# A change to a kernel

A Trainium2 kernel in raw Bass. Each change is traced through the code before it is run; then its result is given, and at the end why.

## The inputs

From the reference program:

~~~python
kernel_name = 'mk_xattn_ffn_d1_seqx_r2_876ec2'
~~~

The reference program's inputs, by name, type and shape:

~~~text
x: float32 [4, 1024, 512]
ctx_1024: float32 [4, 2048, 512]
mask_BxS_bf1: bool [4, 1024]
L0_xattn_W_q: float32 [512, 512]
L0_xattn_W_k: float32 [512, 512]
L0_xattn_W_v: float32 [512, 512]
L0_xattn_W_o: float32 [512, 512]
L0_ffn_rhs: float32 [512, 512]
~~~

## The kernel

This version passes the check below. Parts that the changes do not touch are left out, as marked.

~~~python
import math
from contextlib import ExitStack
import concourse.bass as bass
from concourse import mybir
F32, F32R, BF16, U8, I32 = mybir.dt.float32, mybir.dt.float32r, mybir.dt.bfloat16, mybir.dt.uint8, mybir.dt.int32
ALU, ACT, AX = mybir.AluOpType, mybir.ActivationFunctionType, mybir.AxisListType
B, SQ, SK, D, H = 4, 1024, 2048, 512, 16
DH = D // H
G = 4
P = 128
KC = D // P
QB = 512
KT = SK // P
STEPS = 2 * KT
LAG = 2
RING = 4
CTX_HALF = 256
ROWS = 256
EPS = 1e-5
ROUND = 1.5 * 2 ** 23
CLIP = 50.0
SAFE_NORMS = 0.96 * CLIP * CLIP * DH
CREDIT = 1
THIRDS = 3
BOTH = {
# ... lines 26 to 37 left out
ALONE = {
# ... lines 39 to 47 left out
PIECES = "KVXQOTFN"
SOON = "KQN"
STAGE_C = ("O", "T", "F", "next_orows", "load_xr", "quant", "whole")
DIRECT = (3, 8)
class Segment:
    def __init__(self, a, b, c, prev, more, batches, parts, direct=(), last_a=False):
        self.a, self.b, self.c = a, b, c
        self.prev = prev
        self.last_a = last_a
        self.more = more
        self.batches, self.parts = batches, parts
        self.n = (batches[1] - batches[0]) * (parts[1] - parts[0])
        self.plan = BOTH if b else ALONE
        assert all(kt < KT - RING for kt in direct)
        self.direct = direct
        self.added = [kt for kt in range(KT) if kt not in direct]
        self.adds = len(self.added) - 1
    def at(self, slot):
        return [p for p in self.plan.get(slot, []) if (self.c if p[0] in STAGE_C else self.a)]
    def pieces(self, slot):
        return [p for p in self.at(slot) if p[0] in PIECES]
    def tiles(self):
        out = []
        for slot in range(STEPS):
            for p in self.pieces(slot):
                if p[0] not in "VO" or p[-1] == 0:
                    out.append(p[:-1] if p[0] in "VO" else p)
        return out
    def nth(self, *tile):
        return self.tiles().index(tile) + 1
    def adds_to(self, kt):
        return max(self.added.index(kt), 1) if kt in self.added else None
SEGMENTS = [
# ... lines 81 to 92 left out
FIRST_B, FIRST_C = (min(s for s, g in enumerate(SEGMENTS) if on(g)) for on in (lambda g: g.b, lambda g: g.c))
for before, segment in zip(SEGMENTS, SEGMENTS[1:]):
    segment.direct_before = before.direct
    assert segment.n == 1 or not segment.prev or segment.direct == before.direct
STAGED = 12
COUNTS = {
# ... lines 99 to 120 left out
    def __init__(self, sems, s, it):
        self.sems, self.it, self.s = sems, it, s
        self.seg = SEGMENTS[s] if s < len(SEGMENTS) else None
    def per(self, name, seg):
        if callable(COUNTS[name]):
            return COUNTS[name](seg)
        a, b, c = COUNTS[name]
        return a * seg.a + b * seg.b + c * seg.c
    def wait_alone(self, eng, name, k):
        self.wait(eng, name, k)
        eng.sem_inc(self.sems["waits_alone"], 1)
    def wait(self, eng, name, k):
        base = CREDIT + sum(self.per(name, g) * g.n for g in SEGMENTS[:self.s]) + k
        if self.seg is None or self.seg.n == 1:
            if base >= 1:
                eng.wait_ge(self.sems[name], base)
            return
        per = self.per(name, self.seg)
        assert base >= 1, (name, k, self.s)
        eng.wait_ge(self.sems[name], self.it * per + base if per else base)
def program(nc, x, ctxT, mask, wqT, wkT, wvT, woT, rhsT, out):
    es = ExitStack()
    with es:
        def sb(name, shape, dt=F32):
            return es.enter_context(nc.sbuf_tensor(name, shape, dt))
        def pb(name, shape, dt=F32):
            return es.enter_context(nc.psum_tensor(name, shape, dt))
        def sem(name):
            return es.enter_context(nc.semaphore(name))
        k_parts = nc.dram_tensor("k_parts", (B * G, 2, P, SK), F32).ap()
        q_parts = nc.dram_tensor("q_parts", (B * G, 2, P, SQ), F32).ap()
        v_parts = nc.dram_tensor("v_parts", (B * G, P, KT, P), F32).ap()
        o_parts = nc.dram_tensor("o_parts", (B * G, 2, P, SQ), F32).ap()
        recip_row = nc.dram_tensor("recip_row", (G, QB), F32).ap()
# ... lines 155 to 168 left out
        probs = sb("probs", [P, RING, G, QB])
# ... lines 170 to 211 left out
        def stage_of(seg, n):
            hi, lo, bufs = (stage_hi, stage_lo, 2) if seg.b else (stages_alone[:, 0], stages_alone[:, 1], 4)
            return hi[:, n % bufs, :], lo[:, n % bufs, :], n % bufs, n // bufs
        def squares_of(seg, n):
            at = v_stage[:, :] if seg.b else alone[:, 3 * D:4 * D] if n == 0 else probs[:, 0, n, :]
            return at.bitcast(BF16).rearrange("p (m t) -> p m t", m=KC)
        class Buffers:
            def __init__(self, seg, t):
                self.raw, self.hi, self.lo, self.x_in = raw, ctx_hi, ctx_lo, x_in[:, :]
                if not seg.b:
                    if t == 1:
                        self.raw = alone[:, 0:KC * CTX_HALF].rearrange("p (k t) -> p k t", k=KC)
                        self.hi, self.lo = split_alone[:, 0], split_alone[:, 1]
                        self.x_in = alone[:, 2 * D:3 * D]
# ... lines 226 to 232 left out
        w_loaded = {w: sem(f"w{w}_loaded") for w in "kvqo"}
        w_hi_done, w_done = sem("w_hi_done"), sem("w_done")
        rhs_loaded, mask_loaded, mask_done = sem("rhs_loaded"), sem("mask_loaded"), sem("mask_done")
        rhs_chain, rhs8_ready, rhs_tiles, rhs_copied = sem("rhs_chain"), sem("rhs8_ready"), sem("rhs_tiles"), sem("rhs_copied")
        const_made, diag_ready, scale_full, scale_copied = sem("const_made"), sem("diag_ready"), sem("scale_full"), sem("scale_copied")
        block = es.enter_context(nc.Block())
        NCONST = 6
        def runs(eng, body, between):
            for s, seg in enumerate(SEGMENTS):
                if s in (FIRST_B, FIRST_C):
                    between(Counter(sems, s, 0))
                if seg.n == 1:
                    body(seg, Counter(sems, s, 0), 0)
                else:
                    with eng.Fori(0, seg.n) as it:
                        body(seg, Counter(sems, s, it), it)
        TAIL = SQ // P
# ... lines 250 to 262 left out
        def load_rows(sp, c):
            for part in range(2):
                sp.dma_start(t_rows[c % 2][part][:, :, :].bitcast(F32),
                             o_parts[(B - 1) * G:B * G, part, :, c * ROWS:(c + 1) * ROWS].rearrange("g p t -> p g t")) \
                    .then_inc(ts[f"rows_loaded{c}"], 16)
        def load_residuals(sp, ct, half):
            if half == 0:
                ct.wait_alone(sp, "step_summed", -LAG)
                ct.wait_alone(sp, "add_done", -1)
            sp.dma_start(t_x[:, half * 4:half * 4 + 4, :], x[first_tile + half * 4:first_tile + half * 4 + 4, :, :].rearrange("t p d -> p t d")) \
                .then_inc(ts[f"x_loaded{half}"], 16)
        def last_rows_sync(sp):
            t_start.wait_alone(sp, "o_stored", 0)
            for c in range(G // 2, G):
                sp.wait_ge(ts["o_full"], 2 * (c - 1))
                load_rows(sp, c)
            for t in range(TAIL):
                sp.wait_ge(ts["y_added"], t + 1)
                sp.dma_start(out[first_tile + t, :, :], t_n[:, t, :]).then_inc(ts["y_stored"], 16)
            sp.wait_ge(ts["y_stored"], 16 * TAIL)
            t_start.wait_alone(sp, "y_stored", 0)
        def last_rows_tensor(pe, three_passes):
            t_start.wait(pe, "exp_done", 0)
            def project(t):
                if t % 2 == 0:
                    pe.wait_ge(ts[f"rows_loaded{t // 2}"], 32)
                if t >= 4:
                    pe.wait_ge(ts["x1_done"], t - 3)
                hi, lo = t_rows[t // 2 % 2]
                rows = slice(t % 2 * P, (t % 2 + 1) * P)
                three_passes(scores[:, t % 4, :], (lambda kc: hi[:, kc, rows], lambda kc: lo[:, kc, rows]),
                             (lambda kc: w_hi["o"][:, kc, :], lambda kc: w_lo["o"][:, kc, :]), None).then_inc(ts["o_full"], 1)
            def transpose(t):
                pe.wait_ge(ts["q8_ready"], t + 1)
                if t >= 2:
                    pe.wait_ge(ts["qT_copied"], t - 1)
                for kc in range(KC):
                    last = nc.tensor.transpose(tile[:, t % 2, 0:QB // 2].bitcast(BF16)[:, kc * P:(kc + 1) * P],
                                               t_q8[:, t, kc * P:(kc + 1) * P], ident_bf[:, :])
                last.then_inc(ts["t_full"], 1)
            def feed_forward(t):
                pe.wait_ge(ts["qT_copied"], t + 1)
                if t >= 2:
                    pe.wait_ge(ts["y_scaled"], t - 1)
                elif t == 0:
                    t_start.wait(pe, "sums_copied", 0)
                for kc in range(KC):
                    last = nc.tensor.matmul((wsum, dsum)[t % 2][:, :], t_qT[:, t, kc, :], rhs_q[:, kc, :],
                                            start=(kc == 0), stop=(kc == KC - 1))
                last.then_inc(ts["f_full"], 1)
            for t in range(TAIL + 2):
                if t < TAIL:
                    project(t)
                if t >= 2:
                    transpose(t - 2)
                    feed_forward(t - 2)
        def last_rows_scalar(act):
            def apply(t):
                act.wait_ge(ts["shifted"], t + 1)
                nc.scalar.activation(t_n[:, t, :], t_x[:, t, :], ACT.Identity, bias=t_var[:, t:t + 1], scale=t_rstd[:, t:t + 1]) \
                    .then_inc(ts["applied"], 1)
            def whole(t):
                act.wait_ge(ts["rounded"], t + 1)
                nc.scalar.activation(t_q8[:, t, :], t_n[:, t, :], ACT.Copy, bias=-ROUND).then_inc(ts["q8_ready"], 1)
            def copy(t):
                act.wait_ge(ts["t_full"], t + 1)
                nc.scalar.copy(t_qT[:, t, :, :], tile[:, t % 2, 0:QB // 2].bitcast(BF16).rearrange("p (k t) -> p k t", k=KC)) \
                    .then_inc(ts["qT_copied"], 1)
# ... lines 331 to 336 left out
            def link(ins):
                nonlocal chain
                chain += 1
                ins.then_inc(ts["chain"], 1)
                dve.wait_ge(ts["chain"], chain)
            def residual(t):
                dve.wait_ge(ts[f"x_loaded{t // 4}"], 16)
                dve.wait_ge(ts["o_full"], t + 1)
                nc.vector.scalar_tensor_tensor(t_x[:, t, :], scores[:, t % 4, :], mask_f[:, first_tile + t:first_tile + t + 1],
                                               t_x[:, t, :], ALU.mult, ALU.add).then_inc(ts["x1_done"], 1)
                dve.wait_ge(ts["x1_done"], t + 1)
                link(nc.vector.bn_stats(t_stats[:, t, :], t_x[:, t, :]))
                link(nc.vector.bn_aggr(t_mean_var[:, t, :], t_stats[:, t, :]))
                nc.vector.tensor_scalar(t_var[:, t:t + 1], t_mean_var[:, t, 1:2], EPS, None, ALU.add).then_inc(ts["var_ready"], 1)
            def shift(t):
                dve.wait_ge(ts["rstd_ready"], t + 1)
                nc.vector.tensor_scalar(t_var[:, t:t + 1], t_rstd[:, t:t + 1], t_mean_var[:, t, 0:1], -1.0, ALU.mult, ALU.mult) \
                    .then_inc(ts["shifted"], 1)
            def quantise(t):
                dve.wait_ge(ts["applied"], t + 1)
                link(nc.vector.tensor_reduce(t_amax[:, t:t + 1], t_n[:, t, :], AX.X, ALU.max, apply_absolute_value=True))
                link(nc.vector.tensor_scalar(t_scale[:, t:t + 1], t_amax[:, t:t + 1], 1e-12, 1.0 / 127.0, ALU.max, ALU.mult))
                link(nc.vector.reciprocal(t_inv[:, t:t + 1], t_scale[:, t:t + 1]))
                nc.vector.tensor_scalar(t_n[:, t, :], t_n[:, t, :], t_inv[:, t:t + 1], ROUND, ALU.mult, ALU.add).then_inc(ts["rounded"], 1)
            def scale(t):
                dve.wait_ge(ts["f_full"], t + 1)
                nc.vector.scalar_tensor_tensor(t_n[:, t, :], (wsum, dsum)[t % 2][:, :], t_scale[:, t:t + 1], rhs_scale[:, :],
                                               ALU.mult, ALU.mult).then_inc(ts["y_scaled"], 1)
# ... lines 365 to 373 left out
            def power(t):
                pool.wait_ge(ts["var_ready"], t + 1)
                nc.gpsimd.tensor_tensor(t_rstd[:, t:t + 1], t_var[:, t:t + 1], minus_half[:, :], ALU.pow).then_inc(ts["rstd_ready"], 1)
            def add(t):
                pool.wait_ge(ts["y_scaled"], t + 1)
                nc.gpsimd.tensor_tensor(t_n[:, t, :], t_n[:, t, :], t_x[:, t, :], ALU.add).then_inc(ts["y_added"], 1)
# ... lines 380 to 387 left out
        def _(sp):
# ... lines 389 to 394 left out
            def load_last():
                sp.dma_start(rhs_raw[:, :, :], rhsT).then_inc(rhs_loaded, 16)
                sp.dma_start(mask_u8[:, :], mask).then_inc(mask_loaded, 16)
            def load_k(c, j, quarter):
                src = k_parts[bass.ds(j, 1), :, :, quarter * 4 * P:(quarter + 1) * 4 * P]
                for part in range(2):
                    for twice in range(2):
                        at = 64 * twice + 32 * part
                        sp.dma_start(k_stack[at:at + DH, quarter, :, :].bitcast(F32),
                                     src[:, part].rearrange("o (h d) t -> d (o h) t", d=DH)).then_inc(sems[f"k_loaded{quarter}"], 16)
            def load_v(j, quarter):
                sp.dma_start(v_sb[:, 4 * quarter:4 * quarter + 4, :],
                             v_parts[bass.ds(j, 1), :, 4 * quarter:4 * quarter + 4, :].rearrange("o p t n -> p (o t) n")) \
                    .then_inc(sems[f"v_loaded{quarter}"], 16)
            def load_q(j, qb):
                src = q_parts[bass.ds(j, 1), :, :, qb * QB:(qb + 1) * QB]
                for r in range(4):
                    sp.dma_start(q_stack[DH * r:DH * r + DH, qb, :, :].bitcast(F32),
                                 src[:, r // 2].rearrange("o (h d) t -> d (o h) t", d=DH)).then_inc(sems[f"q_loaded{qb}"], 16)
            def load_raw(dst, rows, half):
                sp.dma_start(dst, ctxT[bass.ds(rows, 1), :, :, half * CTX_HALF:(half + 1) * CTX_HALF].rearrange("o p k t -> p (o k) t")) \
                    .then_inc(sems["raw_loaded"], 16)
            def load_orows(b, c):
                for part, dst in ((0, row_hi), (1, row_lo)):
                    sp.dma_start(dst[:, :, :].bitcast(F32),
                                 o_parts[bass.ds((b - 1) * G, G), part, :, bass.ds(c * ROWS, ROWS)].rearrange("g p t -> p g t")) \
                        .then_inc(sems["orows_loaded"], 16)
            def iteration(seg, ct, b, c):
# ... lines 423 to 425 left out
                for slot in range(STEPS):
                    for p in seg.at(slot):
                        kind, t = p[0], p[-1]
                        if kind == "load_raw" and not (t == 2 and seg.last_a):
                            ct.wait_alone(sp, "ctx_split", t if seg.b else t - 1)
                            load_raw(Buffers(seg, t).raw[:, :, :], j + G + t // 2, t % 2)
                        elif kind == "next_orows":
                            ct.wait_alone(sp, "tile_full", seg.nth("Q", 3) if seg.a else seg.nth("O", 1))
                            ct.wait_alone(sp, "o_stored", 32)
                            if not seg.more:
                                for n in range(G // 2):
                                    load_rows(sp, n)
                                continue
                            load_orows(*((b + 1, 0) if isinstance(c, int) and c == G - 1 else (b, c + 1)))
                        elif kind == "load_xr":
                            ct.wait_alone(sp, "y_added", t)
                            sp.dma_start(xr[:, :], x[bass.ds((j - G) * 2 + t, 1), :, :].rearrange("o p d -> p (o d)")) \
                                .then_inc(sems["xr_loaded"], 16)
                        elif kind == "bound":
                            ct.wait_alone(sp, "bound_ready", 1)
                            sp.dma_start(safe_row[:, :], safe[:, :]).then_inc(sems["bound_gathered"], 16)
                        elif kind == "load_x" and not (t == 2 and seg.last_a):
                            ct.wait_alone(sp, "tile_full", seg.nth("X", t - 1) if seg.b else 0 if t == 1 else seg.nth("X", 0))
                            sp.dma_start(Buffers(seg, t).x_in, x[bass.ds((j + G) * 2 + t, 1), :, :].rearrange("o p d -> p (o d)")) \
                                .then_inc(sems["x_loaded"], 16)
                    if seg is SEGMENTS[FIRST_B - 1] and slot in (3, 5, 7, 9):
                        if slot == 3:
                            for n in [f"{part}_stored{n}" for part in ("hi", "lo") for n in range(4)]:
                                ct.wait_alone(sp, n, 0)
                            load_q(0, 0)
                        else:
                            load_k(ct, 0, (slot - 5) // 2)
                    if slot == 0 and seg.b:
                        for n in [f"{part}_stored{n}" for part in ("hi", "lo") for n in range(4)] + ["v_stored"]:
                            ct.wait_alone(sp, n, 0)
                        ct.wait_alone(sp, "scores_full", 0)
                        load_k(ct, j, 3)
                        load_q(j, 1)
                    if slot == 2 and seg.b:
                        ct.wait_alone(sp, "step_summed", 0)
                        load_v(j, 3)
                    if seg.b and seg.more:
                        if slot == 17:
                            ct.wait_alone(sp, "scores_full", 2 * KT)
# ... lines 470 to 477 left out
                    for first, k, on in ((0, 0, seg.prev), (KT, 1, seg.b)):
                        if not on:
                            continue
                        if slot == first + 2:
                            ct.wait_alone(sp, "denoms_copied", k)
                            sp.dma_start(den_c[:, :], denoms[0:P:DH, :]).then_inc(sems["denoms_spread"], 16)
                        if slot == first + 3 and not (seg.b or seg.c):
                            load_residuals(sp, ct, 1)
                        if slot == first + 5:
# ... lines 487 to 492 left out
                        if slot == first + 10:
                            ct.wait_alone(sp, "attn_split", k)
                            jo = j + k - 1 if k == 0 else j
                            qo = (1 - k) * QB
                            for part, src in ((0, o_hi[:, :].bitcast(F32)), (1, sums[:, :])):
                                sp.dma_start(o_parts[bass.ds(jo, 1), part, :, qo:qo + QB].rearrange("o p t -> (o p) t"), src) \
                                    .then_inc(sems["o_stored"], 16)
                    for p in seg.pieces(slot):
                        kind = p[0]
                        if kind in "KQX":
                            seen_hi += 1
                        if kind in "KQ":
                            if kind == "K":
                                m, dst, width, at = p[2], k_parts, CTX_HALF, c * 2 * CTX_HALF + p[1] * CTX_HALF
                            else:
                                m, dst, width, at = p[1], q_parts, ROWS, c * ROWS
                            hi, lo, s, _ = stage_of(seg, stage)
                            for part, ready, src, n in ((0, "hi_done", hi, f"hi_stored{s}"), (1, "lo_done", lo, f"lo_stored{s}")):
                                ct.wait_alone(sp, ready, seen_hi)
                                sp.dma_start(dst[bass.ds((b + 1) * G + m, 1), part, :, bass.ds(at, width)].rearrange("o p t -> (o p) t"),
                                             src.bitcast(F32)).then_inc(sems[n], 16)
                            stage += 1
                        if kind == "V" and p[3] == THIRDS - 1:
                            n_tile["V"] += 1
                            ct.wait_alone(sp, "v_copied", n_tile["V"])
                            sp.dma_start(v_parts[bass.ds((b + 1) * G, G), :, bass.ds(c * 4 + p[1] * 2 + p[2], 1), :].rearrange("g p o n -> p g (o n)"),
                                         v_stage[:, :].rearrange("p (g n) -> p g n", g=G)).then_inc(sems["v_stored"], 16)
                        if kind == "F":
                            ct.wait_alone(sp, "y_added", p[1] + 1)
                            sp.dma_start(out[bass.ds((j - G) * 2 + p[1], 1), :, :].rearrange("o p d -> p (o d)"), normed[:, :]) \
                                .then_inc(sems["y_stored"], 16)
            for s, seg in enumerate(SEGMENTS):
                if s == 0:
                    load_last()
                    Counter(sems, 0, 0).wait_alone(sp, "ctx_split", 1)
                if s == len(SEGMENTS) - 1:
                    load_residuals(sp, Counter(sems, s, 0), 0)
                if s == FIRST_B:
                    first = Counter(sems, s, 0)
                    first.wait_alone(sp, "v_stored", -64)
                    first.wait_alone(sp, "tile_full", 0)
                    for quarter in range(3):
                        load_v(0, quarter)
                if s == FIRST_C:
                    first = Counter(sems, s, 0)
                    sp.wait_ge(rhs_tiles, KC)
                    first.wait_alone(sp, "tile_full", 0)
                    first.wait_alone(sp, "o_stored", -32)
                    load_orows(seg.batches[0], 0)
                (b0, b1), (c0, c1) = seg.batches, seg.parts
                if seg.n == 1:
                    iteration(seg, Counter(sems, s, 0), b0, c0)
                elif seg.c and c1 == G:
                    for c in range(c0, c1):
                        iteration(seg, Counter(sems, s, c - c0), b0, c)
                else:
                    with sp.Fori(c0, c1) as c:
                        iteration(seg, Counter(sems, s, c - c0 if c0 else c), b0, c)
            last_rows_sync(sp)
        @block.tensor
        def _(pe):
            pe.wait_ge(const_made, NCONST)
            def three_passes(dst, stat, mov, third):
                (sh, sl), (mh, ml) = stat, mov
                todo = [(kc, s, m) for kc in range(KC) for s, m in ((sh, mh), (sl, mh), (sh, ml))]
                size = len(todo) // THIRDS
                lo, hi = (0, len(todo)) if third is None else (third * size, (third + 1) * size)
                for n in range(lo, hi):
                    kc, s, m = todo[n]
                    last = nc.tensor.matmul(dst, s(kc), m(kc), start=(n == 0), stop=(n == len(todo) - 1))
                return last
            def body(seg, ct, it):
                tiles = seg.tiles()
                evac = []
                lo = v = o = t = f = nrm = 0
                for x_ in tiles:
                    if x_[0] in "KXQ":
                        lo += 1
                        evac.append(("lo_done", lo))
                    elif x_[0] == "V":
                        v += 1
                        evac.append(("v_copied", v))
                    elif x_[0] == "O":
                        o += 1
                        evac.append(("x1_done", o))
                    elif x_[0] == "T":
                        t += 1
                        evac.append(("qT_copied", t))
                    elif x_[0] == "F":
                        f += 1
                        evac.append(("y_scaled", f))
                    else:
                        nrm += 1
                        evac.append(("norms_read", nrm))
                lo_x1 = [n + 1 for n, x_ in enumerate([y for y in tiles if y[0] in "KXQ"]) if x_ == ("X", 1)]
                e = sq = 0
                def scores_of(n, pair):
                    qb, kt = divmod(n, KT)
                    if pair == 0 and kt == 0:
                        ct.wait(pe, f"q_loaded{qb}", 64)
                    if pair == 0 and qb == 0 and kt % 4 == 0:
                        ct.wait(pe, f"k_loaded{kt // 4}", 64)
                    ct.wait(pe, "exp_done", 2 * n + pair - 1)
                    for h in (2 * pair, 2 * pair + 1):
                        last = nc.tensor.matmul(scores[:, h, :], k_stack[:, kt // 4, h, (kt % 4) * P:(kt % 4 + 1) * P],
                                                q_stack[:, qb, h, :], start=True, stop=True)
                    last.then_inc(sems["scores_full"], 1)
                def sums_of(n, pair):
                    qb, kt = divmod(n % STEPS, KT)
                    if pair == 0 and kt == 0:
                        ct.wait(pe, "sums_copied", 2 * (n // STEPS) + qb)
                    if pair == 0 and qb == 0 and kt % 4 == 0:
                        ct.wait(pe, f"v_loaded{kt // 4}", 16)
                    ct.wait(pe, "probs_ready", 2 * n + pair + 1)
                    for h in (2 * pair, 2 * pair + 1):
                        last = nc.tensor.matmul(wsum[DH * h:DH * h + DH, :], v_sb[:, kt, DH * h:DH * h + DH],
                                                probs[:, n % RING, h, :], start=(kt == 0), stop=(kt == KT - 1))
                    if pair == 0:
                        return
                    if kt in seg.direct:
                        for h in range(G):
                            last = nc.tensor.matmul(dsum[DH * h:DH * h + DH, :], ones[:, :], probs[:, n % RING, h, :],
                                                    start=(kt == seg.direct[0]), stop=False)
                    last.then_inc(sems["step_summed"], 1)
                    if kt == KT - 1:
                        ct.wait(pe, "add_done", 2 * seg.adds * (2 * (n // STEPS) + qb + 1))
                        for h in range(G):
                            last = nc.tensor.matmul(dsum[DH * h:DH * h + DH, :], ones[:, :], acc[:, h, :],
                                                    start=not (seg.direct_before if n < 0 else seg.direct), stop=True)
                        last.then_inc(sems["acc_summed"], 1)
                for slot in range(STEPS):
                    summing = seg.prev and slot < LAG or seg.b and slot >= LAG
                    for pair in range(2):
                        if seg.b:
                            scores_of(slot, pair)
                    for p in seg.pieces(slot):
                        kind = p[0]
                        opening = kind not in "VO" or p[-1] == 0
                        if opening:
                            if e < 2:
                                for n in ("v_copied", "lo_done", "y_scaled", "qT_copied", "norms_read"):
                                    ct.wait(pe, n, 0)
                            else:
                                ct.wait(pe, *evac[e - 2])
                            e += 1
                        bank = (e - 1) % 2
                        full = kind not in "VO" or p[-1] == THIRDS - 1
                        third = None if kind not in "VO" else p[-1]
                        ctx = Buffers(seg, p[1])
                        if ct.s == 0 and kind in "KVQ" and p[1] == 0 and opening:
                            pe.wait_ge(w_done, "KVQ".index(kind) + 1)
                        if kind == "K":
                            _, hf, m = p
                            ct.wait(pe, "ctx_split", hf + 1)
                            cols = slice(m * P, (m + 1) * P)
                            last = three_passes(tile[:, bank, 0:CTX_HALF],
                                                (lambda kc: w_hi["k"][:, kc, cols], lambda kc: w_lo["k"][:, kc, cols]),
                                                (lambda kc: ctx.hi[:, kc, :], lambda kc: ctx.lo[:, kc, :]), third)
                        elif kind == "V":
                            _, hf, t_, _h = p
                            ct.wait(pe, "ctx_split", hf + 1)
                            rows = slice(t_ * P, (t_ + 1) * P)
                            last = three_passes(tile[:, bank, :],
                                                (lambda kc: ctx.hi[:, kc, rows], lambda kc: ctx.lo[:, kc, rows]),
                                                (lambda kc: w_hi["v"][:, kc, :], lambda kc: w_lo["v"][:, kc, :]), third)
                        elif kind == "X":
                            ct.wait(pe, "xn_ready", p[1] + 1)
                            for kc in range(KC):
                                last = nc.tensor.transpose(tile[:, bank, kc * P:(kc + 1) * P], ctx.x_in[:, kc * P:(kc + 1) * P], ident[:, :])
                        elif kind == "Q":
                            m = p[1]
                            ct.wait(pe, "lo_done", lo_x1[0])
                            cols = slice(m * P, (m + 1) * P)
                            last = three_passes(tile[:, bank, 0:ROWS],
                                                (lambda kc: w_hi["q"][:, kc, cols], lambda kc: w_lo["q"][:, kc, cols]),
                                                (lambda kc: row_hi[:, kc, :], lambda kc: row_lo[:, kc, :]), third)
                        elif kind == "O":
                            ct.wait(pe, "orows_loaded", 32)
                            rows = slice(p[1] * P, (p[1] + 1) * P)
                            last = three_passes(tile[:, bank, :],
                                                (lambda kc: row_hi[:, kc, rows], lambda kc: row_lo[:, kc, rows]),
                                                (lambda kc: w_hi["o"][:, kc, :], lambda kc: w_lo["o"][:, kc, :]), third)
                        elif kind == "T":
                            ct.wait(pe, "q8_ready", p[1] + 1)
                            for kc in range(KC):
                                last = nc.tensor.transpose(tile[:, bank, 0:QB // 2].bitcast(BF16)[:, kc * P:(kc + 1) * P],
                                                           q8[:, kc * P:(kc + 1) * P], ident_bf[:, :])
                        elif kind == "N":
                            sq += KC
                            ct.wait(pe, "squared", sq)
                            for m in range(KC):
                                last = nc.tensor.matmul(tile[0:H, bank, 0:ROWS], head_sum[:, m, :], squares_of(seg, p[1])[:, m, :],
                                                        start=(m == 0), stop=(m == KC - 1))
                        else:
                            ct.wait(pe, "qT_copied", p[1] + 1)
                            for kc in range(KC):
                                last = nc.tensor.matmul(tile[:, bank, :], qT[:, kc, :], rhs_q[:, kc, :],
                                                        start=(kc == 0), stop=(kc == KC - 1))
                        if full:
                            last.then_inc(sems["tile_full"], 1)
                    if summing:
                        for pair in range(2):
                            sums_of(slot - LAG, pair)
            def between(ct):
                if ct.s == FIRST_B:
                    pe.wait_ge(diag_ready, KC)
                    for c in range(KC):
                        last = nc.tensor.matmul(scores[:, 0, c * P:(c + 1) * P], ones_sq, scale_diag[:, c * P:(c + 1) * P],
                                                start=True, stop=True)
                    last.then_inc(scale_full, 1)
                    pe.wait_ge(scale_copied, 1)
                    return
                for n in ("v_copied", "lo_done", "norms_read"):
                    ct.wait(pe, n, 0)
                for c in range(KC):
                    pe.wait_ge(rhs8_ready, c + 1)
                    if c >= 2:
                        pe.wait_ge(rhs_copied, c - 1)
                    for kc in range(KC):
                        last = nc.tensor.transpose(tile[:, c % 2, 0:QB // 2].bitcast(BF16)[:, kc * P:(kc + 1) * P],
                                                   rhs_q8[c][:, kc * P:(kc + 1) * P], ident_bf[:, :])
                    last.then_inc(rhs_tiles, 1)
                pe.wait_ge(rhs_copied, KC)
                pe.wait_ge(w_done, 4)
            runs(pe, body, between)
            last_rows_tensor(pe, three_passes)
        @block.scalar
        def _(act):
            def weight_hi(i, w):
                act.wait_ge(w_loaded[w], 16)
                nc.scalar.copy(w_hi[w][:, :, :], probs[:, i, :, :]).then_inc(w_hi_done, 1)
            start = Counter(sems, 0, 0)
            start.wait(act, "raw_loaded", 16)
            nc.scalar.copy(ctx_hi[:, :, :], raw[:, :, :]).then_inc(sems["ctx_hi_done"], 1)
            weight_hi(0, "k")
            weight_hi(1, "v")
            weight_hi(2, "q")
            def between(ct):
                if ct.s == FIRST_B:
                    weight_hi(3, "o")
                    act.wait_ge(scale_full, 1)
                    nc.scalar.copy(rhs_scale[:, :], scores[:, 0, :]).then_inc(scale_copied, 1)
                    return
                for c in range(KC):
                    act.wait_ge(rhs_tiles, c + 1)
                    nc.scalar.copy(rhs_q[:, :, c * P:(c + 1) * P],
                                   tile[:, c % 2, 0:QB // 2].bitcast(BF16).rearrange("p (k n) -> p k n", k=KC)).then_inc(rhs_copied, 1)
            def body(seg, ct, it):
                full = hi = v = t = stage = 0
                for slot in range(STEPS):
                    if seg.b:
                        kt = slot % KT
                        for pair in range(2):
                            ct.wait(act, "scores_full", 2 * slot + pair + 1)
                            if pair == 0 and (seg.prev or slot >= RING):
                                old = slot - RING
                                ct.wait(act, "step_summed", old + 1)
                                oq, ok = divmod(old % STEPS, KT)
                                if ok in seg.added:
                                    ct.wait(act, "add_done", 2 * (seg.adds * (2 * (old // STEPS) + oq) + seg.adds_to(ok)))
                            nc.scalar.activation(probs[:, slot % RING, 2 * pair:2 * pair + 2, :], scores[:, 2 * pair:2 * pair + 2, :],
                                                 ACT.Exp, scale=1.0 / math.sqrt(DH)).then_inc(sems["exp_done"], 1)
                    for p in seg.at(slot):
                        kind = p[0]
                        if kind == "split" and not (p[1] == 2 and seg.last_a):
                            hf = p[1]
                            ct.wait(act, "raw_loaded", 16 * (hf + 1))
                            if seg.b:
                                ct.wait(act, "tile_full", seg.nth("V", hf - 1, 1))
                            else:
                                ct.wait(act, "tile_full", seg.nth("V", 0, 1) if hf == 2 else 0)
                            buffers = Buffers(seg, hf)
                            nc.scalar.copy(buffers.hi[:, :, :], buffers.raw[:, :, :]).then_inc(sems["ctx_hi_done"], 1)
                        if kind == "whole":
                            ct.wait(act, "rounded", p[1] + 1)
                            nc.scalar.activation(q8[:, :], normed[:, :], ACT.Copy, bias=-ROUND).then_inc(sems["q8_ready"], 1)
                        if kind not in PIECES or kind in "VO" and p[-1] < THIRDS - 1:
                            continue
                        full += 1
                        bank = (full - 1) % 2
                        if kind in "KXQVT":
                            ct.wait(act, "tile_full", full)
                        if kind in "KQ":
                            to, _, s, before = stage_of(seg, stage)
                            ct.wait(act, f"hi_stored{s}", 16 * before)
                            ct.wait(act, "lo_done", max(hi - 1, 0))
                            nc.scalar.copy(to, tile[:, bank, 0:ROWS]).then_inc(sems["hi_done"], 1)
                            if seg.b:
                                ct.wait(act, "v_stored", 16 * v)
                            ct.wait(act, "hi_done", hi + 1)
                            nc.scalar.activation(squares_of(seg, p[1] if kind == "K" else 2)[:, p[-1], :], to.bitcast(F32), ACT.Square).then_inc(sems["squared"], 1)
                            stage += 1
                            hi += 1
                        elif kind == "X":
                            ct.wait(act, "tile_full", seg.nth("O", p[1]) if seg.c else 0)
                            nc.scalar.copy(row_hi[:, :, p[1] * P:(p[1] + 1) * P],
                                           tile[:, bank, :].rearrange("p (k t) -> p k t", k=KC)).then_inc(sems["hi_done"], 1)
                            hi += 1
                        elif kind == "V":
                            ct.wait(act, "v_stored", 16 * v)
                            nc.scalar.copy(v_stage[:, :], tile[:, bank, :]).then_inc(sems["v_copied"], 1)
                            v += 1
                        elif kind == "T":
                            nc.scalar.copy(qT[:, :, :], tile[:, bank, 0:QB // 2].bitcast(BF16).rearrange("p (k t) -> p k t", k=KC)) \
                                .then_inc(sems["qT_copied"], 1)
                    for first, k, on in ((0, 0, seg.prev), (KT, 1, seg.b)):
                        if on and slot == first + 1:
                            ct.wait(act, "acc_summed", k)
                            ct.wait(act, "attn_normed", 2 * (k - 1))
                            nc.scalar.copy(denoms[:, :], dsum[:, :]).then_inc(sems["denoms_copied"], 1)
                            ct.wait(act, "o_stored", 32 * (k - 1))
                            nc.scalar.copy(sums[:, :], wsum[:, :]).then_inc(sems["sums_copied"], 1)
            runs(act, body, between)
            last_rows_scalar(act)
        @block.vector
        def _(dve):
            chain = [0]
            def link(ins):
                chain[0] += 1
                ins.then_inc(rhs_chain, 1)
                dve.wait_ge(rhs_chain, chain[0])
            nc.vector.memset(ones[:, :], 1.0).then_inc(const_made, 1)
            nc.vector.memset(ones_sq, 1.0).then_inc(const_made, 1)
            nc.vector.memset(minus_half[:, :], -0.5).then_inc(const_made, 1)
            link(nc.vector.memset(norms[:, :], 0.0))
            link(nc.vector.memset(head_sum[:, :, :], 0.0))
            for h in range(G):
                for g in range(G):
                    link(nc.vector.memset(head_sum[DH * h:DH * h + DH, g, g * G + h:g * G + h + 1], 1.0))
            def weight_lo(i, w):
                dve.wait_ge(w_hi_done, i + 1)
                nc.vector.tensor_tensor(w_lo[w][:, :, :], probs[:, i, :, :], w_hi[w][:, :, :].bitcast(F32), ALU.subtract).then_inc(w_done, 1)
            start = Counter(sems, 0, 0)
            start.wait(dve, "ctx_hi_done", 1)
            nc.vector.tensor_tensor(ctx_lo[:, :, :], raw[:, :, :], ctx_hi[:, :, :].bitcast(F32), ALU.subtract).then_inc(sems["ctx_split"], 1)
            weight_lo(0, "k")
            weight_lo(1, "v")
            weight_lo(2, "q")
            def between(ct):
                if ct.s == FIRST_C:
                    return
                dve.wait_ge(rhs_loaded, 16)
                link(nc.vector.tensor_reduce(w_amax[:, :], rhs_raw[:, :, :], AX.X, ALU.max, apply_absolute_value=True))
                link(nc.vector.tensor_scalar(w_scale[:, :], w_amax[:, :], 1e-12, 1.0 / 127.0, ALU.max, ALU.mult))
                dve.wait_ge(const_made, NCONST)
                for c in range(KC):
                    nc.vector.tensor_scalar(scale_diag[:, c * P:(c + 1) * P], ident[:, :], w_scale[:, c:c + 1], None, ALU.mult).then_inc(diag_ready, 1)
                weight_lo(3, "o")
                link(nc.vector.reciprocal(w_inv[:, :], w_scale[:, :]))
                for c in range(KC):
                    link(nc.vector.tensor_scalar(rhs_raw[:, c, :], rhs_raw[:, c, :], w_inv[:, c:c + 1], ROUND, ALU.mult, ALU.add))
                    nc.vector.tensor_scalar(rhs_q8[c], rhs_raw[:, c, :], ROUND, None, ALU.subtract).then_inc(rhs8_ready, 1)
                dve.wait_ge(mask_loaded, 16)
                nc.vector.tensor_copy(mask_f[:, :], mask_u8[:, :]).then_inc(mask_done, 1)
                dve.wait_ge(mask_done, 1)
                dve.wait_ge(scale_copied, 1)
            def iteration(seg, ct, it, clip):
                links = adds = lo = stage = var = 0
                i_c = it + sum(g.n for g in SEGMENTS[:ct.s] if g.c)
                def link2(ins):
                    nonlocal links
                    links += 1
                    ins.then_inc(sems["dve_chain"], 1)
                    ct.wait(dve, "dve_chain", links)
                def layer_stats(src, u):
                    nonlocal var
                    link2(nc.vector.bn_stats(stats[:, :], src))
                    dve.sem_inc(sems["waits_alone"], 1)
                    link2(nc.vector.bn_aggr(mean_var[:, u, :], stats[:, :]))
                    ct.wait(dve, "rstd_ready", var)
                    nc.vector.tensor_scalar(var_eps[:, u:u + 1], mean_var[:, u, 1:2], EPS, None, ALU.add).then_inc(sems["var_ready"], 1)
                    var += 1
                lo_exp, hi_exp = math.exp(-CLIP), math.exp(CLIP)
                def row_work(p):
                    nonlocal stage, lo
                    kind, t = p[0], p[1] if len(p) > 1 else 0
                    own = Buffers(seg, t)
                    if kind == "split" and not (t == 2 and seg.last_a):
                        ct.wait(dve, "ctx_hi_done", t + 1)
                        nc.vector.tensor_tensor(own.lo[:, :, :], own.raw[:, :, :], own.hi[:, :, :].bitcast(F32), ALU.subtract) \
                            .then_inc(sems["ctx_split"], 1)
                    elif kind == "stats":
                        ct.wait(dve, "x_loaded", 16 * (t + 1))
                        layer_stats(own.x_in, 0)
                    elif kind == "apply":
                        ct.wait(dve, "rstd_ready", var)
                        nc.vector.tensor_scalar(own.x_in, own.x_in, mean_var[:, 0, 0:1], rstd[:, 0:1], ALU.subtract, ALU.mult) \
                            .then_inc(sems["xn_ready"], 1)
                    elif kind == "bound":
                        nc.vector.tensor_scalar(safe[:, :], norms[:, 0:1], norms[:, 1:2], SAFE_NORMS, ALU.mult, ALU.is_le) \
                            .then_inc(sems["bound_ready"], 1)
                    elif kind == "flag":
                        ct.wait(dve, "bound_gathered", 16)
                        nc.vector.tensor_reduce(all_safe[:, :], safe_row[:, :], AX.X, ALU.min).then_inc(sems["flag_ready"], 1)
                    elif kind == "quant":
                        ct.wait(dve, "rstd_ready", var)
                        ct.wait(dve, "y_stored", 16 * t)
                        link2(nc.vector.tensor_scalar(normed[:, :], xr[:, :], mean_var[:, 1, 0:1], rstd[:, 1:2], ALU.subtract, ALU.mult))
                        link2(nc.vector.tensor_reduce(amax[:, :], normed[:, :], AX.X, ALU.max, apply_absolute_value=True))
                        link2(nc.vector.tensor_scalar(row_scale[:, :], amax[:, :], 1e-12, 1.0 / 127.0, ALU.max, ALU.mult))
                        link2(nc.vector.reciprocal(inv_scale[:, :], row_scale[:, :]))
                        nc.vector.tensor_scalar(normed[:, :], normed[:, :], inv_scale[:, 0:1], ROUND, ALU.mult, ALU.add) \
                            .then_inc(sems["rounded"], 1)
                    if kind not in PIECES or kind in "VO" and p[-1] < THIRDS - 1:
                        return
                    full = seg.nth(*(p[:-1] if kind in "VO" else p))
                    bank = (full - 1) % 2
                    if kind in "KQ":
                        staged_hi, to, s, before = stage_of(seg, stage)
                        ct.wait(dve, "hi_done", lo + 1)
                        ct.wait(dve, f"lo_stored{s}", 16 * before)
                        nc.vector.tensor_tensor(to, tile[:, bank, 0:ROWS], staged_hi.bitcast(F32), ALU.subtract) \
                            .then_inc(sems["lo_done"], 1)
                        stage += 1
                        lo += 1
                    elif kind == "X":
                        ct.wait(dve, "hi_done", lo + 1)
                        cols = slice(t * P, (t + 1) * P)
                        nc.vector.tensor_tensor(row_lo[:, :, cols], tile[:, bank, :].rearrange("p (k t) -> p k t", k=KC),
                                                row_hi[:, :, cols].bitcast(F32), ALU.subtract).then_inc(sems["lo_done"], 1)
                        lo += 1
                    elif kind == "O":
                        link2(nc.vector.tensor_copy(mask_cur[:, :], mask_f[:, bass.ds(i_c * 2 + t, 1)]))
                        ct.wait(dve, "tile_full", full)
                        ct.wait(dve, "xr_loaded", 16 * (t + 1))
                        nc.vector.scalar_tensor_tensor(xr[:, :], tile[:, bank, :], mask_cur[:, 0:1], xr[:, :], ALU.mult, ALU.add) \
                            .then_inc(sems["x1_done"], 1)
                        ct.wait(dve, "x1_done", t + 1)
                        layer_stats(xr[:, :], 1)
                    elif kind == "N":
                        ct.wait(dve, "tile_full", full)
                        nc.vector.tensor_reduce(norm[:, :], tile[0:H, bank, 0:ROWS], AX.X, ALU.max).then_inc(sems["norms_read"], 1)
                        ct.wait(dve, "norms_read", t + 1 if seg.b else (1, 3, 2)[t])
                        col = slice(0, 1) if p[2] == "k" else slice(1, 2)
                        link2(nc.vector.tensor_tensor(norms[:, col], norms[:, col], norm[:, :], ALU.max))
                    elif kind == "F":
                        ct.wait(dve, "tile_full", full)
                        nc.vector.scalar_tensor_tensor(normed[:, :], tile[:, bank, :], row_scale[:, 0:1], rhs_scale[:, :], ALU.mult, ALU.mult) \
                            .then_inc(sems["y_scaled"], 1)
                for slot in range(STEPS):
                    if seg.b and slot:
                        for p in seg.at(slot - 1):
                            if p[0] not in SOON:
                                row_work(p)
                    if seg.b:
                        qb, kt = divmod(slot, KT)
                        for pair in range(2):
                            heads = slice(2 * pair, 2 * pair + 2)
                            now = probs[:, slot % RING, heads, :]
                            ct.wait(dve, "exp_done", 2 * slot + pair + 1)
                            if clip:
                                nc.vector.tensor_scalar(now, now, hi_exp, lo_exp, ALU.min, ALU.max).then_inc(sems["probs_ready"], 1)
                                ct.wait(dve, "probs_ready", 2 * slot + pair + 1)
                            else:
                                dve.sem_inc(sems["probs_ready"], 1)
                            if pair == 1:
                                for p in seg.at(slot):
                                    if p[0] in SOON:
# ... lines 951 to 960 left out
                    for first, k, on in ((0, 0, seg.prev), (KT, 1, seg.b)):
                        if on and slot == first + 4:
                            ct.wait(dve, "denoms_spread", 16 * k)
                            nc.vector.reciprocal(recip_c[:, :], den_c[:, :]).then_inc(sems["recips_ready"], 1)
# ... lines 965 to 969 left out
            def body(seg, ct, it):
                if not seg.b:
                    iteration(seg, ct, it, False)
                    return
                ct.wait_alone(dve, "flag_ready", 0)
                is_safe = dve.value_load(all_safe[0:1, 0:1], min_val=0, max_val=1)
                with dve.If(is_safe == 0):
                    iteration(seg, ct, it, True)
                with dve.Else():
                    iteration(seg, ct, it, False)
# ... lines 980 to 982 left out
        def _(pool):
# ... lines 984 to 990 left out
            def normalise(ct, k):
                ct.wait(pool, "recips_loaded", 16 * k)
                ct.wait(pool, "sums_copied", k)
                nc.gpsimd.tensor_tensor(o_hi[:, :], sums[:, :], denoms[:, :], ALU.mult).then_inc(sems["attn_normed"], 1)
                nc.gpsimd.tensor_tensor(sums[:, :], sums[:, :], denoms[:, :], ALU.mult).then_inc(sems["attn_normed"], 1)
                ct.wait(pool, "attn_normed", 2 * k)
                nc.gpsimd.tensor_tensor(sums[:, :], sums[:, :], o_hi[:, :].bitcast(F32), ALU.subtract).then_inc(sems["attn_split"], 1)
            def body(seg, ct, it):
                var = 0
                def power(u):
                    nonlocal var
                    var += 1
                    ct.wait(pool, "var_ready", var)
                    nc.gpsimd.tensor_tensor(rstd[:, u:u + 1], var_eps[:, u:u + 1], minus_half[:, :], ALU.pow).then_inc(sems["rstd_ready"], 1)
                for slot in range(STEPS):
                    for p in seg.at(slot):
                        if p[0] == "stats" or p[0] == "O" and p[2] == THIRDS - 1:
                            power(0 if p[0] == "stats" else 1)
                        if p[0] == "F":
                            ct.wait(pool, "y_scaled", p[1] + 1)
                            nc.gpsimd.tensor_tensor(normed[:, :], normed[:, :], xr[:, :], ALU.add).then_inc(sems["y_added"], 1)
                    for first, k, on in ((0, 0, seg.prev), (KT, 1, seg.b)):
                        if on and slot == first + 8 and (seg.b or seg.c):
                            normalise(ct, k)
            runs(pool, body, lambda ct: None)
            last_rows_gpsimd(pool, normalise)
def kernel(**inputs):
# ... lines 1018 to 1020 left out
    def chunks(w):
        return np.ascontiguousarray(w.reshape(KC, P, D).transpose(1, 0, 2))
# ... lines 1023 to 1032 left out
    args = {n: nc.dram_tensor(n, a.shape, mybir.dt.from_np(a.dtype), kind="ExternalInput").ap() for n, a in arrays.items()}
    y = nc.dram_tensor("y", (B * SQ // P, P, D), F32, kind="ExternalOutput").ap()
# ... lines 1035 to 1038 left out
~~~

## The check

Each version is built for the chip and then run in the instruction-level simulator with its race detector on. The run must end, and the outputs must be finite and agree with the reference within bounds. A version can fail by a data race, a semaphore race, a deadlock, NaN or inf, wrong values, a read of memory that it has not written, or a refusal by the build. The simulator fills memory that was never written with NaN and refuses most reads of bytes that still belong to an earlier tile.

## Change 1, to the kernel above

~~~diff
--- before.py
+++ after.py
@@ -690,9 +690,10 @@
                                                         start=(kc == 0), stop=(kc == KC - 1))
                         if full:
                             last.then_inc(sems["tile_full"], 1)
-                    if summing:
-                        for pair in range(2):
-                            sums_of(slot - LAG, pair)
+                    if summing and slot % 2 == 1:
+                        for step in (slot - LAG - 1, slot - LAG):
+                            for pair in range(2):
+                                sums_of(step, pair)
             def between(ct):
                 if ct.s == FIRST_B:
                     pe.wait_ge(diag_ready, KC)
~~~

### Trace

1. The diff has one hunk, in the tensor `body`. The call `sums_of(slot - LAG, pair)` on every summing slot becomes two steps, `(slot - LAG - 1, slot - LAG)`, on odd slots only. It touches reads of `probs`, `v_sb`, `ones` and `acc`, PSUM `wsum` and `dsum`, waits on `sums_copied`, `v_loaded*`, `probs_ready`, `add_done`, and increments of `step_summed` and `acc_summed`. No name, shape or operand is new.

2. Is every step still summed once and in order? With LAG = 2, slot 1 does steps -2, -1 under `seg.prev and slot < LAG`. Slot 3 does 0, 1; slot 17 does 14, 15; slot 31 does 28, 29. Steps 30, 31 fall to slot 1 of the next iteration as -2, -1, where slot 0 used to do -2. A segment without `prev` skips slot 1 and starts with 0, 1 at slot 3. So nothing is lost or doubled: odd steps keep their slot and even steps come one slot later.

3. Does the ring of four still suffice? ACT before `exp` at slot s waits `step_summed` for `old = slot - RING`.
 - s = 4 needs step 0, which the tensor queue issues at slot 3.
 - s = 5 needs step 1, also slot 3.
 - s = 6 needs step 2, at slot 5; s = 7 needs step 3, also slot 5.
 - s = 0 needs step -4 (28 of the previous trip, slot 31); s = 2 needs -2, from slot 1.
 An overwrite of `probs` is still held by the count, so there is no race on the ring.

4. Can the later even step close a cycle? Scores of slot s wait `exp_done` at `2 * n + pair - 1`, which is exp of slot s-1 for the same pair. Before scores(6) the queue has passed steps 2, 3, as it had before the change. Before scores(5) it has passed only 0, 1 where it used to have passed 2 as well; exp(5) needs only step 1. Scores(5) needs exp(4), which needs step 0, issued at slot 3. Scores(7) needs exp(6), which needs step 2, issued at slot 5. Every demand points backwards in the tensor queue.

5. Could row pieces of an odd slot block the sums behind them? Pieces at slot 5 now sit ahead of step 2, which exp(6) needs. But exp(6) already needed scores(6), which stand after those pieces. The vector queue runs non-`SOON` work of slot 5 ahead of its `exp_done` wait for slot 6, and `SOON` work after exp(5). Exp(5) needs step 1 from slot 3. The suspicion gains no new edge.

6. What of the sums' own waits? Step 0 at slot 3 waits `sums_copied` 0, and step 16 at slot 19 waits 1. ACT raises that at slot 17 after `acc_summed`, which comes from step 15, still at slot 17. Step 1 at slot 3 waits `probs_ready` 4, as before, and step 0 before it wants less. Quarter 3 of V is first read by step 12, now slot 15; its load is issued at sync slot 2 behind step -1, an odd step still at slot 1. These are closed by unchanged values of the counts.

7. PSUM groups: `wsum` opens at kt 0 and closes at kt 15. Where `seg.direct` is set, `dsum` opens at kt 3 (slot 5), adds kt 8 (now slot 11), and takes `acc` at kt 15 (slot 17); elsewhere it opens at kt 15 with `acc`. The instruction order of matmuls into each of these regions is the same. The PSUM page of the Trainium skill has PSUM writes land in issue order, so the accumulation is unchanged. The `denoms` copy precedes `sums_copied` on ACT, so kt 3 of the next half follows both reads.

8. Do the removed even-slot waits protect something else by implication? Scores banks have the explicit `exp_done` wait. The `tile` banks have `ct.wait(pe, *evac[e - 2])` or the five waits for e < 2. X, Q, O, T, N and F each name their producer's semaphore. None leans on `probs_ready`.

9. Other readers of `step_summed`: `load_residuals` waits `-LAG`, i.e. step 29, still slot 31. Lines 470-477 and 951-960 and the plans are left out, so waits there are not judged. An even count of `step_summed` is reached at the same slot as before; only odd counts come later.

10. The riskiest access is exp overwriting `probs[:, slot % RING]` at an even slot, whose step was summed one slot later. `ct.wait(act, "step_summed", old + 1)` closes it, and the tensor queue reaches that sum before the scores that exp needs. Arithmetic is identical. The forecast is a pass, with the unseen sync waits as the remaining doubt.

Verdict before the run: it passes the check (chance of passing: 91 in 100).

### Result

The version failed with a data race.

~~~text
RaceCondition: Single-core race (core 0)
WRITE(probs) without proper synchronization with prior op READ(probs) which is DVE instruction #160, but this WRITE is only synchronized with DVE instructions through #159.
Prior Instruction I-14384 : DVE TensorTensor wait:S[w_hi_done]>=4 out=[dt.float32r@wo_lo_set:[[2048, 128], [1, 2048]]] in=[dt.float32@probs_set+6144:[[8192, 128], [1, 2048]], dt.float32@wo_hi_set:[[2048, 128], [1, 2048]]] op=AluOpType.subtract  update:S[w_done]++1
Current Instruction I-10399 : ACT Activation wait:S[scores_full]>=8 out=[dt.float32@probs_set+6144:[[8192, 128], [1, 1024]]] in=[dt.float32@scores_set:[[2048, 128], [1, 1024]], 0, 0.17677669529663687, 0] func=ActivationFunctionType.Exp  update:S[exp_done]++1
~~~

## Trying a fix

The message sets the read of `probs` quarter 3 (offset 6144 = 3 * 4 * 512) by `weight_lo(3, "o")`, DVE instruction #160, against ACT's `exp` of slot 3, pair 0: its `scores_full` wait is CREDIT 1 + 7 = 8. This ACT write is ordered only through DVE #159. The printed guard starts at `slot >= RING` without `seg.prev`, so that slot takes no `step_summed` wait. Before the change, step 0 at slot 2 made PE wait for `probs_ready`, which DVE raises after `weight_lo(3)`, ahead of `scores_of(3)`. `if summing and slot % 2 == 1:` moves that wait behind those scores. The repair must order the read before the write; ACT, the writer, can wait for `w_done` 4 directly. Quarters 0 to 2 are already covered by PE's `w_done` waits 1 to 3.

~~~diff
--- before.py
+++ after.py
@@ -734,4 +734,5 @@
                     act.wait_ge(scale_full, 1)
                     nc.scalar.copy(rhs_scale[:, :], scores[:, 0, :]).then_inc(scale_copied, 1)
+                    act.wait_ge(w_done, 4)
                     return
                 for c in range(KC):
~~~

`w_done` reaches 4 only when `weight_lo(3, "o")` has completed, so every later `exp` follows its read. No cycle arises: DVE needs `w_hi_done` 4, raised earlier on ACT, and asks for `scale_copied` only after that subtraction, while ACT raises it before the new wait. No count or space changes. The remaining risk is another ordering lent by the moved `probs_ready` waits to left-out aliases or sync waits; it looks small. Chance of passing: 87 in 100.

The patched version passed the check.

The run bears out the missing order, and the added wait cures it while keeping the paired sums; the patched version was not run on a chip. The exps of slots 0 to 2, which do not touch `probs[:, 3]`, now also wait. `pe.wait_ge(w_done, 4)` after `pe.wait_ge(scale_copied, 1)` is another place; that form was not run. That quarters 0 to 2 are covered rests partly on the left-out plan of the first segment.

## Why change 1 failed

The architecture page of the Trainium skill says that engines run in parallel and order only by semaphores. Before the change, the DVE read of `probs[:, 3]` and the ACT write over it were ordered only through the tensor queue, and no printed wait on ACT named the read's own count, `w_done` 4. A chip has the same gap. Six exps run before the overwrite, so the overlap may seldom occur; not run.

The trace in hindsight. Step 3 went wrong: "An overwrite of `probs` is still held by the count, so there is no race on the ring." It tried slots 4 to 7, then 0 and 2 of a segment with a predecessor. Slots 0 to 3 of the first segment with `seg.b` have no such wait.

Step 8 asked the right question, but looked only at the scores and `tile` banks and at what the row pieces read. As the answer to that question, its "None leans on `probs_ready`" is false. Listing every user of `probs` would have shown `nc.vector.tensor_tensor(w_lo[w][:, :, :], probs[:, i, :, :], ...)` with i = 3, run in `between` at FIRST_B. On the printed lines of the failing version no ACT wait before slot 3 names `w_done`; the tensor queue's `pe.wait_ge(w_done, 4)` stands in the FIRST_C branch.

Step 10 repeats the error by resting the ring on `step_summed` alone. The slot counts in steps 2, 6 and 7 hold on recount.

To carry over. When a change delays a wait on one queue, list what that wait ordered indirectly for other engines, including start-up uses of a shared buffer. Check the first trip separately wherever a guard such as `seg.prev or slot >= RING` skips the direct wait.
